# A change to a kernel

A Trainium2 kernel in raw Bass. Each change is traced through the code before it is run; then its result is given, and at the end why.

## The inputs

From the reference program:

~~~python
kernel_name = 'mk_metaformer_d1_conv_nchw384_r4_bbacc4'
~~~

The reference program's inputs, by name, type and shape:

~~~text
x: float32 [4, 96, 56, 56]
L0_conv_xl: float32 [1]
L0_conv_qkv_w: float32 [288, 96]
L0_conv_proj_w: float32 [96, 96]
L0_conv_proj_b: float32 [96]
L0_ffn_gate_w: float32 [96, 4]
L0_ffn_gate_b: float32 [4]
L0_ffn_w1: float32 [4, 96, 384]
L0_ffn_b1: float32 [4, 384]
L0_ffn_w2: float32 [4, 384, 96]
L0_ffn_b2: float32 [4, 96]
~~~

## The kernel

This version passes the check below. Parts that the changes do not touch are left out, as marked.

~~~python
from contextlib import ExitStack
import numpy as np
import concourse.bass as bass
from concourse import mybir
F32 = mybir.dt.float32
F16 = mybir.dt.float16
ALU = mybir.AluOpType
ACT = mybir.ActivationFunctionType
AX = mybir.AxisListType
B, C, H, W = 4, 96, 56, 56
SP = 8
G = H // SP
GP = G + 2
N = G * G
K9 = 3 * GP
PT = 2 * W
TU = SP * W // PT
UT = TU * PT
U = B * G
T = G * TU
IMG = H * W
TOK = B * IMG
HEADS = 8
HD = C // HEADS
E = 4
HID = 4 * C
CH = HID // 128
CB = C + 1
WS = 64.0
BANK = 512
ZONE = 32
NEG = -1.0e30
def constants():
    p = np.arange(128)
    cell = (p % W) // SP + 1
    col = np.arange(GP)
    near = np.where(np.abs(col[None] - cell[:, None]) <= 1, 0.0, NEG)
    e = np.arange(E)
    below = np.tile((e[None, :] < e[:, None]).reshape(1, E * E), (128, 1))
    rank = np.tile((e - 1.5)[None], (128, 1))
    table = np.concatenate([np.eye(128), np.tile(near, (1, 3)), below, rank], axis=1)
    inner = np.zeros((GP, GP))
    inner[1:-1, 1:-1] = 1.0
    row = np.tile(np.concatenate([inner.reshape(-1), np.zeros(9)]), (1, B))
    return table.astype(np.float32), row.astype(np.float32)
AW = GP * GP + 9
def build(nc, x, xtok, table, inner, wqkv, wproj, bproj, gate_w, gate_b, w1, b1, w2, b2, gates, out):
    with ExitStack() as ctx:
        def sb(name, shape, dt=F32):
            return ctx.enter_context(nc.sbuf_tensor(name, shape, dt))
        def sem(name):
            return ctx.enter_context(nc.semaphore(name))
# ... lines 53 to 63 left out
        wproj_sb = sb("wproj_sb", [CB, C])
        gate_hl = sb("gate_hl", [CB, 2 * E], F16)
        w1_hi = sb("w1_hi", [CB, E * HID], F16)
        w1_lo = sb("w1_lo", [CB, E * HID], F16)
        w2_hi = sb("w2_hi", [128, E * CH, C], F16)
        w2_lo = sb("w2_lo", [128, E * CH, C], F16)
        b2_sb = sb("b2_sb", [C, E])
        gate_st = sb("gate_st", [CB, E])
        xt = sb("xt", [PT, 2, T, CB])
        xm = xt[:, 1, :, 0:C]
        x16 = xt[:, 0, :, :].rearrange("p t c -> p (t c)").bitcast(F16)[:, 0:2 * T * C].rearrange(
            "p (t h c) -> p t h c", h=2, c=C)
        st = sb("st", [PT, T, 6])
        mom = sb("mom", [PT, 5, T])
        rstd = sb("rstd", [PT, T])
        minus_half = sb("minus_half", [PT, 1])
        sf = sb("sf", [C, GP * GP])
        sf16 = sb("sf16", [C, 2, GP * GP], F16)
        aff = sb("aff", [PT, T, K9])
        affs = sb("affs", [PT, 2, T])
        aff16 = sb("aff16", [PT, T, 3 * ZONE], F16)
        affT = sb("affT", [3 * ZONE, TOK], F16)
        sft = sb("sft", [CB, B * N])
        zeros = sb("zeros", [PT, CB])
        sftT = sb("sftT", [N, B, C])
        srec = sb("srec", [N, B])
        sfn = sb("sfn", [C, B, N])
        xnC = sb("xnC", [C, 2, IMG], F16)
        qk = xnC[0:HD, :, :].rearrange("p h n -> p (h n)").bitcast(F32)
        q = qk[:, 0:HEADS * B * N].rearrange("p (h n) -> p h n", h=HEADS)
        k = qk[:, HEADS * B * N:2 * HEADS * B * N].rearrange("p (h n) -> p h n", h=HEADS)
# ... lines 95 to 105 left out
        STAGED = 2 * E * (HID + CH * C)
        big = sb("big", [128, max(8 * CH * UT, STAGED + 2 * T * CB)], F16)
        w1_st = big[0:CB, 0:2 * E * HID].bitcast(F32)
        w2_st = big[:, 2 * E * HID:2 * E * HID + 2 * E * CH * C].bitcast(F32)
        prob = big[0:N, 0:2 * B * HEADS * N].bitcast(F32).rearrange("p (b h n) -> p b h n", b=B, h=HEADS)
        probT = big[0:N, 2 * B * HEADS * N:4 * B * HEADS * N].bitcast(F32).rearrange(
            "p (b h n) -> p b h n", b=B, h=HEADS)
        images = [xt[:, 0, :, :], xt[:, 1, :, :],
                  big[0:PT, STAGED:STAGED + 2 * T * CB].bitcast(F32).rearrange("p (t c) -> p t c", c=CB)]
        HW_ = CH * UT
        h32 = [big[:, 2 * i * HW_:2 * (i + 1) * HW_].bitcast(F32).rearrange("p (c n) -> p c n", c=CH)
               for i in range(2)]
        hh = [big[:, (4 + i) * HW_:(5 + i) * HW_].rearrange("p (c n) -> p c n", c=CH) for i in range(2)]
        hl = [big[:, (6 + i) * HW_:(7 + i) * HW_].rearrange("p (c n) -> p c n", c=CH) for i in range(2)]
        gb = [sb(f"gb{i}", [C, E, UT]) for i in range(3)]
        res = [sb(f"res{i}", [C, UT]) for i in range(3)]
        acc = [sb(f"acc{i}", [C, UT]) for i in range(2)]
        ps = ctx.enter_context(nc.psum_tensor("ps", [128, 8, BANK], F32))
        names = """consts_in xa_in0 xa_in1 xa_in2 xb_in0 xb_in1 xb_in2 xm_in0 xm_in1 init_done pool_init weights_ready weights_step zeros_step
            moments_ready rstd_ready xn_ready sf_ready xnC_done
            hi_ready lo_ready grid_step logits_done shifted exp_ready aff_ready aff_hi aff_lo sft_done sft_ready affT_done affT_ready
            attn_pe attn_dve attn_act attn_step so_hi so_lo norm1_step norm3_step
            side_done side_read x2_ready x2_hi x2_lo xhl_ready gate_shifted gate_exp gate_ready gT_copied gates_out
            z_done hh_ready h_ready hl_ready y_done y_read sum_done unit_in0 unit_in1 unit_in2
            out_stored0 out_stored1 out_stored2""".split()
        S = {n: sem(n) for n in names}
        N_CONST = 11
        N_POOL = 5
        CUT = 4
        def image(b):
            return images[b % 3]
        LOGITS, SUPER = (0, 1, 5, 6), 7
        def turn_order():
            for b in range(B + 1):
                if b < B:
                    for r in range(G):
                        yield "xn", b, r
                if b > 0:
                    for r in range(G):
                        yield "aff", b - 1, r
        turns = list(turn_order())
        def turn_bank(kind, b, r):
            return 2 + turns.index((kind, b, r)) % 3
        def turn_before(kind, b, r):
            n = turns.index((kind, b, r))
            return turns[n - 3] if n >= 3 else None
        block = ctx.enter_context(nc.Block())
        def rowcols(b, r):
            return bass.ds(b * IMG + r * UT, UT)
        SIDE, Y = 7, 6
        PIX, MEAN, SCALE, TURN, GATE, GT = 2, 9, 11, 13, 20, 26
        early = {PIX + r: ("pix", r) for r in range(G)} | {TURN + r: ("turn", r) for r in range(G)}
        early |= {GATE: ("gate", 0), GT: ("gT", 0)}
        SLOTS = G * E
# ... lines 160 to 166 left out
        def visit(b, kind, r):
            if isinstance(b, int) and b == -1:
                return alone.index((kind, r))
            if isinstance(b, int) and b == B - 1:
                return len(alone) + (B - 1) * len(order) + r
            return b * len(order) + (len(alone) + order.index((kind, r)))
        def banks_of(b):
            n = BANK // C
            return (2 * b, range(0, n)), (2 * b + 1, range(n, G))
        def buf(r):
            return r % 2 if r < G - 1 else 2
        def uses(b, r):
            return b * 3 + (r // 2 + 1) if r < G - 1 else b + 1
        @block.sync
        def _(sp):
            def load_phase1(b):
                for part, t0, t1 in (("a", 0, CUT * TU), ("b", CUT * TU, T)):
                    sp.dma_start(image(b)[:, t0:t1, 0:C], xtok[:, b, t0:t1, :]
                                 ).then_inc(S[f"x{part}_in{b % 3}"], 16)
            load_phase1(0)
            for dst, src in ((tab[:], table), (wqkv_sb[:], wqkv), (wproj_sb[0:C, :], wproj),
                             (wproj_sb[C:CB, :], bproj), (gate_st[0:C, :], gate_w), (gate_st[C:CB, :], gate_b)):
                sp.dma_start(dst, src).then_inc(S["consts_in"], 16)
            load_phase1(1)
            for dst, src in ((w1_st[0:C, :], w1), (w1_st[C:CB, :], b1), (w2_st, w2), (b2_sb[:], b2)):
                sp.dma_start(dst, src).then_inc(S["consts_in"], 16)
            sp.wait_ge(S["init_done"], 1)
            sp.dma_start(aoT[C:CB, :, :], inner.rearrange("o (b n) -> o b n", b=B)).then_inc(S["consts_in"], 16)
            load_phase1(2)
            for b in range(3, B):
                sp.wait_ge(S["sft_done"], b - 2)
                load_phase1(b)
            def load_unit(b, r, with_gates=True):
                k_ = buf(r)
                sp.dma_start(res[k_][:], x[:, rowcols(b, r)]).then_inc(S[f"unit_in{k_}"], 16)
                sp.dma_start(gb[k_][:], gates[:, rowcols(b, r)].unsqueeze(0).to_broadcast([C, E, UT])
                             ).then_inc(S[f"unit_in{k_}"], 16)
            def store_unit(b, r):
                k_ = buf(r)
                sp.wait_ge(S["sum_done"], b * SLOTS + ((r + 1) * E + 2))
                sp.dma_start(out[:, rowcols(b, r)], res[k_][:]).then_inc(S[f"out_stored{k_}"], 16)
                sp.wait_ge(S[f"out_stored{k_}"], uses(b, r) * 16)
            sp.wait_ge(S["gates_out"], 16)
            for r in (0, 1, G - 1):
                load_unit(0, r)
            with sp.Fori(0, B - 1) as b:
                for r in range(G):
                    store_unit(b, r)
                    if r < 4:
                        load_unit(b, r + 2)
                    else:
                        if r == 4:
                            sp.wait_ge(S["gates_out"], b * 16 + 32)
                        load_unit(b + 1, r - 4 if r < G - 1 else r)
            for r in range(G):
                store_unit(B - 1, r)
                if r < 4:
                    load_unit(B - 1, r + 2)
        @block.gpsimd
        def _(pool):
            pool.memset(minus_half[:], -0.5).then_inc(S["pool_init"], 1)
            pool.wait_ge(S["pool_init"], 1)
            def inverse_deviation(n):
                pool.wait_ge(S["moments_ready"], n + 1)
                pool.tensor_tensor(rstd[:], mom[:, 4, :], minus_half[:].to_broadcast([PT, T]),
                                   ALU.pow).then_inc(S["rstd_ready"], 1)
            inverse_deviation(0)
            for n, (what, value) in enumerate(((xt[:, :, :, C:CB], 1.0), (images[2][:, :, C:CB], 1.0),
                                               (xhl[C:CB, 0, :], 1.0), (xhl[C:CB, 1, :], 0.0))):
                pool.memset(what, value).then_inc(S["pool_init"], 1)
                pool.wait_ge(S["pool_init"], n + 2)
            for n in range(1, B + 1):
                inverse_deviation(n)
            def high_part(img, r):
                pool.wait_ge(S["x2_ready"], img * G + (r + 1))
                pool.tensor_tensor(x16[:, r * TU:(r + 1) * TU, 0, :], xm[:, r * TU:(r + 1) * TU, :],
                                   zeros[:, 0:C].unsqueeze(1).to_broadcast([PT, TU, C]), ALU.add
                                   ).then_inc(S["x2_hi"], 1)
                pool.wait_ge(S["x2_hi"], img * G + (r + 1))
            for r in range(G):
                high_part(0, r)
            def add_experts(b, last):
                for r in range(G):
                    for e in range(E):
                        if not last and r * E + e == MEAN:
                            inverse_deviation(b + (B + 1))
                        if not last and 0 <= r * E + e - SCALE - 1 < G:
                            high_part(b + 1, r * E + e - SCALE - 1)
                        n = b * SLOTS + (r * E + e)
                        pool.wait_ge(S["y_read"], n + 2)
                        pool.wait_ge(S["sum_done"], n + 2)
                        pool.tensor_tensor(res[buf(r)][:], res[buf(r)][:], acc[e % 2][:], ALU.add
                                           ).then_inc(S["sum_done"], 1)
            with pool.Fori(0, B - 1) as b:
                add_experts(b, False)
            add_experts(B - 1, True)
        @block.scalar
        def _(act):
            act.wait_ge(S["init_done"], 1)
            def channel_major(b):
                for r in range(G):
                    act.wait_ge(S["xnC_done"], b * G + r + 1)
                    act.copy(xnC[:, 0, r * UT:(r + 1) * UT], ps[0:C, turn_bank("xn", b, r), 0:UT]
                             ).then_inc(S["hi_ready"], 1)
            channel_major(0)
            for b in range(B):
                act.wait_ge(S["shifted"], b + 1)
                act.activation(aff[:], aff[:], ACT.Exp, scale=float(C) ** -0.5 / (SP * SP)).then_inc(S["exp_ready"], 1)
                if b + 1 < B:
                    channel_major(b + 1)
                act.wait_ge(S["aff_ready"], b + 1)
                for zone in (0, 2):
                    act.copy(aff16[:, :, zone * ZONE:zone * ZONE + K9], aff[:]).then_inc(S["aff_hi"], 1)
                for r in range(G):
                    act.wait_ge(S["affT_done"], b * G + r + 1)
                    act.copy(affT[:, rowcols(b, r)], ps[0:3 * ZONE, turn_bank("aff", b, r), 0:UT // 2].bitcast(F16)
                             ).then_inc(S["affT_ready"], 1)
            act.wait_ge(S["attn_pe"], 3)
            act.copy(k.rearrange("p (a h) n -> p a (h n)", h=2), ps[0:HD, 4:8, 0:2 * B * N]
                     ).then_inc(S["attn_act"], 1)
            act.wait_ge(S["attn_dve"], 5)
            act.activation(prob, prob, ACT.Exp, scale=float(HD) ** -0.5).then_inc(S["attn_act"], 1)
            for b in range(B):
                act.wait_ge(S["attn_pe"], 9 + b)
                for bank, rows in banks_of(b):
                    ins = act.copy(so[0:ZONE, b * G + rows[0]:b * G + rows[-1] + 1, :],
                                   ps[0:ZONE, bank, 0:len(rows) * C].rearrange("p (n c) -> p n c", c=C))
                ins.then_inc(S["so_hi"], 1)
                act.wait_ge(S["so_hi"], 2 * b + 1)
                act.copy(so[ZONE:2 * ZONE, b * G:(b + 1) * G, :], so[0:ZONE, b * G:(b + 1) * G, :]
                         ).then_inc(S["so_hi"], 1)
            def side(b, slot, img):
                r = slot - TURN
                if 0 <= r < G:
                    n = visit(b, "turn", r)
                    act.wait_ge(S["side_done"], n + 1)
                    act.copy(xhl[0:C, :, rowcols(img, r)],
                             ps[0:C, SIDE, 0:UT].bitcast(F16).rearrange("p (h n) -> p h n", h=2)
                             ).then_inc(S["side_read"], 1)
                if slot == GATE + 1:
                    act.wait_ge(S["gate_shifted"], img + 1)
                    act.activation(gl[:], gl[:], ACT.Exp, scale=1.0 / WS).then_inc(S["gate_exp"], 1)
                if slot == GT:
                    n = visit(b, "gT", 0)
                    act.wait_ge(S["side_done"], n + 1)
                    act.copy(gT[:], ps[0:T * E, SIDE, 0:PT]).then_inc(S["side_read"], 1)
                    act.wait_ge(S["side_read"], n + 1)
                    act.dma_start(gates[:, bass.ds(img * IMG, IMG)].rearrange("e (t p) -> t e p", p=PT),
                                  gT[:]).then_inc(S["gates_out"], 16)
            def hidden(i, e):
                z = ps[:, CH * (e % 2):CH * (e % 2) + CH, 0:UT]
                act.wait_ge(S["z_done"], i + 1)
                act.wait_ge(S["y_done"], i)
                act.activation(hh[e % 2], z, ACT.Gelu, scale=1.0 / WS).then_inc(S["hh_ready"], 1)
                act.activation(h32[e % 2], z, ACT.Gelu, scale=1.0 / WS).then_inc(S["h_ready"], 1)
            def load_image(img):
                for part, (t0, t1) in enumerate(((0, CUT * TU), (CUT * TU, T))):
                    act.dma_start(xm[:, t0:t1, :], xtok[:, bass.ds(img, 1), t0:t1, :].rearrange(
                        "p o t c -> p (o t) c")).then_inc(S[f"xm_in{part}"], 16)
# ... lines 326 to 329 left out
            act.wait_ge(S["z_done"], 1)
            act.activation(hh[0], ps[:, 0:CH, 0:UT], ACT.Gelu, scale=1.0 / WS).then_inc(S["hh_ready"], 1)
            act.activation(h32[0], ps[:, 0:CH, 0:UT], ACT.Gelu, scale=1.0 / WS).then_inc(S["h_ready"], 1)
            with act.Fori(0, B - 1) as b:
                act.wait_ge(S["x2_lo"], b * G + G)
# ... lines 335 to 341 left out
        def _(dve):
            class Steps:
                def __init__(self, name):
                    self.sem, self.base, self.n = S[name], 0, 0
                def image(self, b, per):
                    assert self.n in (0, per), self.n
                    self.base, self.n = b * per, 0
                def mark(self, ins):
                    ins.then_inc(self.sem, 1)
                    self.n += 1
                def settle(self):
                    dve.wait_ge(self.sem, self.base + self.n)
                def link(self, ins):
                    self.mark(ins)
                    self.settle()
            s = Steps("zeros_step")
            s.mark(dve.memset(sf[:], 0.0))
            s.mark(dve.memset(sf16[:], 0.0))
            s.mark(dve.memset(zeros[:], 0.0))
            s.mark(dve.memset(aff16[:], 0.0))
            s.mark(dve.memset(so[:], 0.0))
            for n, (name, start) in enumerate((("y_done", 1), ("y_read", 1), ("h_ready", 1), ("sum_done", 2))):
                dve.memset(asm[:, 0, n:n + 1], 0.0).then_inc(S[name], start)
            s.settle()
            dve.memset(aoT[:], 0.0).then_inc(S["init_done"], 1)
            def moments(s, eps):
                me, mo, qe, qo = (st[:, :, i] for i in (1, 4, 2, 5))
                s.mark(dve.tensor_tensor(mom[:, 1, :], me, mo, ALU.subtract))
                s.mark(dve.tensor_tensor(mom[:, 0, :], me, mo, ALU.add))
                s.link(dve.tensor_tensor(mom[:, 2, :], qe, qo, ALU.add))
                s.mark(dve.scalar_tensor_tensor(out=mom[:, 3, :], in0=mom[:, 1, :], scalar=0.25,
                                                in1=mom[:, 1, :], op0=ALU.mult, op1=ALU.mult))
                s.mark(dve.tensor_scalar(mom[:, 0, :], mom[:, 0, :], 0.5, None, ALU.mult))
                s.link(dve.tensor_scalar(mom[:, 2, :], mom[:, 2, :], 1.0 / C, eps, ALU.mult, ALU.add))
                dve.tensor_tensor(mom[:, 4, :], mom[:, 3, :], mom[:, 2, :], ALU.add).then_inc(
                    S["moments_ready"], 1)
            def per_token(v, t0, t1):
                return v[:, t0:t1].unsqueeze(2).to_broadcast([PT, t1 - t0, C])
            def centre(img, r0, r1):
                t0, t1 = r0 * TU, r1 * TU
                return dve.tensor_tensor(img[:, t0:t1, :], img[:, t0:t1, :], per_token(mom[:, 0, :], t0, t1),
                                         ALU.subtract)
            def scale(img, r, ready):
                t0, t1 = r * TU, (r + 1) * TU
                dve.tensor_tensor(img[:, t0:t1, :], img[:, t0:t1, :], per_token(rstd, t0, t1), ALU.mult
                                  ).then_inc(ready, 1)
            def split_weights():
                s = Steps("weights_step")
                dve.wait_ge(S["consts_in"], 16 * N_CONST)
                s.mark(dve.tensor_copy(ident16[:], ident))
                for hi, lo, src in ((gate_hl[:, 0:E], gate_hl[:, E:2 * E], gate_st[:]),
                                    (w1_hi[:], w1_lo[:], w1_st),
                                    (w2_hi[:].rearrange("p a c -> p (a c)"),
                                     w2_lo[:].rearrange("p a c -> p (a c)"), w2_st)):
                    s.link(dve.tensor_scalar(hi, src, WS, None, ALU.mult))
                    s.mark(dve.scalar_tensor_tensor(out=lo, in0=src, scalar=WS, in1=hi, op0=ALU.mult,
                                                    op1=ALU.subtract))
                s.settle()
                dve.tensor_scalar(b2_sb[:], b2_sb[:], WS, None, ALU.mult).then_inc(S["weights_ready"], 1)
                dve.wait_ge(S["weights_ready"], 1)
            s = Steps("norm1_step")
            def statistics(b):
                for part, t0, t1 in (("a", 0, CUT * TU), ("b", CUT * TU, T)):
                    dve.wait_ge(S[f"x{part}_in{b % 3}"], 16 * (b // 3 + 1))
                    for t in range(t0, t1):
                        ins = dve.bn_stats(st[:, t, :], image(b)[:, t, 0:C])
                s.link(ins)
                moments(s, 1e-6)
                dve.wait_ge(S["moments_ready"], b + 1)
                s.mark(centre(image(b)[:, :, 0:C], 0, G))
            def finish_norm(b):
                s.settle()
                dve.wait_ge(S["rstd_ready"], b + 1)
                for r in range(G):
                    scale(image(b)[:, :, 0:C], r, S["xn_ready"])
            def channels(b):
                grid = Steps("grid_step")
                grid.base = b
                for r in range(G):
                    z = ps[0:C, turn_bank("xn", b, r), 0:UT]
                    dve.wait_ge(S["hi_ready"], b * G + r + 1)
                    dve.tensor_tensor(xnC[:, 1, r * UT:(r + 1) * UT], z, xnC[:, 0, r * UT:(r + 1) * UT],
                                      ALU.subtract)
                    dve.tensor_reduce(sf[:, (r + 1) * GP + 1:(r + 1) * GP + 1 + G],
                                      z.rearrange("p (i j s) -> p j i s", i=SP, s=SP), AX.XY, ALU.add
                                      ).then_inc(S["lo_ready"], 1)
                dve.wait_ge(S["lo_ready"], b * G + G)
                inner_rows = slice(GP, GP * (G + 1))
                grid.link(dve.tensor_copy(sf16[:, 0, inner_rows], sf[:, inner_rows]))
                dve.tensor_tensor(sf16[:, 1, inner_rows], sf[:, inner_rows], sf16[:, 0, inner_rows], ALU.subtract
                                  ).then_inc(S["sf_ready"], 1)
            statistics(0)
            finish_norm(0)
            channels(0)
            for b in range(B):
                if b + 1 < B:
                    statistics(b + 1)
                if b == 0:
                    split_weights()
                dve.wait_ge(S["logits_done"], b + 1)
                if b > 0:
                    dve.wait_ge(S["aff_hi"], 2 * b)
                    dve.wait_ge(S["aff_lo"], b)
                for half in range(2):
                    for n, bank in enumerate(LOGITS):
                        t0, t1 = n * 2 * TU, min((n + 1) * 2 * TU, T)
                        tiles = aff[:, t0:t1, :]
                        z = ps[0:PT, bank, 0:(t1 - t0) * 2 * K9].rearrange("p (t h n) -> p t h n", h=2, n=K9)
                        s.mark(dve.tensor_tensor(
                            tiles, z[:, :, half, :],
                            near[0:PT, :].unsqueeze(1).to_broadcast([PT, t1 - t0, K9]) if half == 0 else tiles,
                            ALU.add))
                    s.settle()
                s.link(dve.tensor_reduce(affs[:, 0, :], aff[:], AX.X, ALU.max))
                dve.tensor_tensor(aff[:], aff[:], affs[:, 0, :].unsqueeze(2).to_broadcast([PT, T, K9]),
                                  ALU.subtract).then_inc(S["shifted"], 1)
                if b + 1 < B:
                    finish_norm(b + 1)
                dve.wait_ge(S["exp_ready"], b + 1)
                s.link(dve.tensor_reduce(affs[:, 1, :], aff[:], AX.X, ALU.add))
                s.link(dve.reciprocal(affs[:, 1, :], affs[:, 1, :]))
                dve.tensor_tensor(aff[:], aff[:], affs[:, 1, :].unsqueeze(2).to_broadcast([PT, T, K9]),
                                  ALU.mult).then_inc(S["aff_ready"], 1)
                if b + 1 < B:
                    channels(b + 1)
                dve.wait_ge(S["aff_ready"], b + 1)
                dve.wait_ge(S["aff_hi"], b * 2 + 1)
                dve.tensor_tensor(aff16[:, :, ZONE:ZONE + K9], aff[:], aff16[:, :, 0:K9],
                                  ALU.subtract).then_inc(S["aff_lo"], 1)
                dve.wait_ge(S["sft_done"], b + 1)
                dve.tensor_copy(sft[:, bass.ds(b * N, N)].rearrange("p (i j) -> p i j", j=G),
                                ps[0:CB, 7, 0:GP * GP].rearrange("p (i j) -> p i j", j=GP)[:, 1:G + 1, 1:G + 1]
                                ).then_inc(S["sft_ready"], 1)
            s = Steps("attn_step")
            def grid(bank, rows, cols, n):
                return ps[0:rows, bank, 0:n * cols].rearrange("p (b c) -> p b c", b=n)
            dve.wait_ge(S["attn_pe"], 1)
            sT = grid(0, N, CB, B)
            s.link(dve.tensor_scalar(srec[:], sT[:, :, C], 1e-12, None, ALU.add))
            s.link(dve.reciprocal(srec[:], srec[:]))
            dve.tensor_tensor(sftT[:], sT[:, :, 0:C], srec[:].unsqueeze(2).to_broadcast([N, B, C]),
                              ALU.mult).then_inc(S["attn_dve"], 1)
            dve.wait_ge(S["attn_pe"], 2)
            dve.tensor_copy(sfn[:], grid(1, C, N, B)).then_inc(S["attn_dve"], 1)
            dve.wait_ge(S["attn_pe"], 3)
            dve.tensor_copy(q.rearrange("p (a h) n -> p a (h n)", h=2), ps[0:HD, 0:4, 0:2 * B * N]
                            ).then_inc(S["attn_dve"], 1)
            dve.wait_ge(S["attn_pe"], 4)
            dve.tensor_copy(vT[:], grid(0, N, C, B)).then_inc(S["attn_dve"], 1)
            dve.wait_ge(S["attn_pe"], 5)
            sc = ps[0:N, 4:8, 0:HEADS * N].rearrange("p b (h n) -> p b h n", h=HEADS)
            def stat(i):
                return asm[:, i, :].rearrange("p (b h) -> p b h", b=B)
            s.link(dve.tensor_reduce(stat(0), sc, AX.X, ALU.max))
            dve.tensor_tensor(prob, sc, stat(0).unsqueeze(3).to_broadcast([N, B, HEADS, N]),
                              ALU.subtract).then_inc(S["attn_dve"], 1)
            dve.wait_ge(S["attn_act"], 2)
            s.link(dve.tensor_reduce(stat(1), prob, AX.X, ALU.add))
            s.link(dve.reciprocal(asm[:, 2, :], asm[:, 1, :]))
            dve.wait_ge(S["attn_pe"], 6)
# ... lines 502 to 504 left out
            dve.tensor_tensor(ao[:].rearrange("p b (h d) -> p (b h) d", h=HEADS),
                              ps[0:N, 4, 0:B * C].rearrange("p (g d) -> p g d", d=HD),
                              asm[:, 2, :].unsqueeze(2).to_broadcast([N, B * HEADS, HD]),
                              ALU.mult).then_inc(S["attn_dve"], 1)
            dve.wait_ge(S["attn_pe"], 8)
            for b in range(B):
# ... lines 511 to 514 left out
            for b in range(B):
                dve.wait_ge(S["so_hi"], 2 * b + 1)
                for bank, rows in banks_of(b):
                    units = slice(b * G + rows[0], b * G + rows[-1] + 1)
                    ins = dve.tensor_tensor(so[2 * ZONE:3 * ZONE, units, :],
                                            ps[0:ZONE, bank, 0:len(rows) * C].rearrange("p (n c) -> p n c", c=C),
                                            so[0:ZONE, units, :], ALU.subtract)
                ins.then_inc(S["so_lo"], 1)
            s = Steps("norm3_step")
            PER = 24
            def side_first(b, slot, img):
                r = slot - PIX
                if 0 <= r < G:
                    if r == 0:
                        s.image(img, PER)
                    if r in (0, CUT):
                        dve.wait_ge(S[f"xm_in{r // CUT}"], img * 16 + 16)
                    dve.wait_ge(S["side_done"], visit(b, "pix", r) + 1)
                    rows = xm[:, r * TU:(r + 1) * TU, :]
                    dve.tensor_tensor(rows, rows, ps[0:PT, SIDE, 0:TU * C].rearrange("p (t c) -> p t c", c=C),
                                      ALU.add).then_inc(S["side_read"], 1)
            def side_last(b, slot, img):
                r = slot - PIX
                if 0 <= r < G:
                    dve.wait_ge(S["side_read"], visit(b, "pix", r) + 1)
                    for t in range(r * TU, (r + 1) * TU):
                        ins = dve.bn_stats(st[:, t, :], xm[:, t, :])
                    if r == G - 1:
                        s.link(ins)
                if slot == MEAN:
                    moments(s, 1e-5)
                    dve.wait_ge(S["moments_ready"], img + (B + 1))
                for k_, (r0, r1) in enumerate(((0, 2), (2, 4), (4, G))):
                    if slot == MEAN + k_:
                        s.mark(centre(xm, r0, r1))
                r = slot - SCALE
                if 0 <= r < G:
                    if r == 0:
                        s.settle()
                        dve.wait_ge(S["rstd_ready"], img + (B + 1))
                    scale(xm, r, S["x2_ready"])
                r = slot - SCALE - 1
                if 0 <= r < G:
                    dve.wait_ge(S["x2_hi"], img * G + (r + 1))
                    dve.wait_ge(S["x2_ready"], img * G + (r + 1))
                    rows = slice(r * TU, (r + 1) * TU)
                    dve.tensor_tensor(x16[:, rows, 1, :], xm[:, rows, :], x16[:, rows, 0, :], ALU.subtract
                                      ).then_inc(S["x2_lo"], 1)
                if slot == GATE + 1:
# ... lines 564 to 572 left out
            def over_experts(v):
                return v.unsqueeze(2).to_broadcast([PT, T, E])
            def gate_logits(b, img):
                n = visit(b, "gate", 0)
                dve.wait_ge(S["side_done"], n + 1)
                dve.tensor_reduce(gl[:], ps[0:PT, SIDE, 0:2 * T * E].rearrange("p (t h e) -> p t e h", h=2, e=E),
                                  AX.X, ALU.add).then_inc(S["side_read"], 1)
                dve.wait_ge(S["side_read"], n + 1)
                s.link(dve.tensor_reduce(gs[:, 0, :], gl[:], AX.X, ALU.max))
                dve.tensor_tensor(gl[:], gl[:], over_experts(gs[:, 0, :]), ALU.subtract
                                  ).then_inc(S["gate_shifted"], 1)
            pair = gc[:].rearrange("p t (e j) -> p t e j", e=E)
            def gate_probabilities(img):
                dve.wait_ge(S["gate_exp"], img + 1)
                s.link(dve.tensor_reduce(gs[:, 1, :], gl[:], AX.X, ALU.add))
                s.link(dve.reciprocal(gs[:, 1, :], gs[:, 1, :]))
                s.link(dve.tensor_tensor(gl[:], gl[:], over_experts(gs[:, 1, :]), ALU.mult))
            def gate_pairs():
                s.link(dve.tensor_tensor(pair, gl[:].unsqueeze(2).to_broadcast([PT, T, E, E]),
                                         gl[:].unsqueeze(3).to_broadcast([PT, T, E, E]), ALU.is_ge))
                s.link(dve.tensor_tensor(gc[:], gc[:], below[0:PT, :].unsqueeze(1).to_broadcast([PT, T, E * E]),
                                         ALU.mult))
            def gate_ranks():
                s.mark(dve.tensor_reduce(ga[:, 0, :, :], pair, AX.X, ALU.add))
                s.link(dve.tensor_reduce(ga[:, 1, :, :], gc[:].rearrange("p t (e j) -> p t j e", e=E), AX.X,
                                         ALU.add))
                s.link(dve.tensor_tensor(ga[:, 0, :, :], ga[:, 0, :, :], ga[:, 1, :, :], ALU.subtract))
            def gate_chosen():
                s.link(dve.tensor_tensor(ga[:, 0, :, :], ga[:, 0, :, :],
                                         rankmax[0:PT, :].unsqueeze(1).to_broadcast([PT, T, E]), ALU.is_lt))
                s.link(dve.tensor_tensor(gl[:], gl[:], ga[:, 0, :, :], ALU.mult))
            def gate_weights():
                s.link(dve.tensor_reduce(gs[:, 2, :], gl[:], AX.X, ALU.add))
                s.link(dve.tensor_scalar(gs[:, 2, :], gs[:, 2, :], WS, WS * 1e-9, ALU.mult, ALU.add))
                s.link(dve.reciprocal(gs[:, 2, :], gs[:, 2, :]))
                dve.tensor_tensor(gl[:], gl[:], over_experts(gs[:, 2, :]), ALU.mult
                                  ).then_inc(S["gate_ready"], 1)
            def low_part(i, e):
                dve.wait_ge(S["h_ready"], i + 2)
                dve.tensor_tensor(hl[e % 2], h32[e % 2], hh[e % 2], ALU.subtract).then_inc(S["hl_ready"], 1)
            def residual(b, r):
                dve.wait_ge(S[f"unit_in{buf(r)}"], uses(b, r) * 32)
                dve.wait_ge(S["side_done"], visit(b, "res", r) + 1)
                dve.tensor_tensor(res[buf(r)][:], res[buf(r)][:], ps[0:C, SIDE, 0:UT], ALU.add
                                  ).then_inc(S["side_read"], 1)
            def weigh(i, r, e):
                dve.wait_ge(S["y_done"], i + 2)
                dve.wait_ge(S["sum_done"], i + 1)
                dve.scalar_tensor_tensor(out=acc[e % 2][:], in0=ps[0:C, Y, 0:UT], scalar=b2_sb[:, e:e + 1],
                                         in1=gb[buf(r)][:, e, :], op0=ALU.add, op1=ALU.mult
                                         ).then_inc(S["y_read"], 1)
            def experts(b, last):
# ... lines 625 to 642 left out
            with dve.Fori(0, B - 1) as b:
                experts(b, False)
            s.image(0, PER)
            experts(B - 1, True)
        @block.tensor
        def _(pe):
            pe.wait_ge(S["consts_in"], 16 * N_CONST)
            def free_bank(kind, b, r):
                before = turn_before(kind, b, r)
                if before is not None:
                    kind0, b0, r0 = before
                    pe.wait_ge(S["lo_ready" if kind0 == "xn" else "affT_ready"], b0 * G + r0 + 1)
            def channels(b):
                for r in range(G):
                    pe.wait_ge(S["xn_ready"], b * G + r + 1)
                    free_bank("xn", b, r)
                    for j in range(TU):
                        ins = pe.transpose(ps[0:C, turn_bank("xn", b, r), j * PT:(j + 1) * PT],
                                           image(b)[:, r * TU + j, 0:C], ident[0:PT, 0:PT])
                    ins.then_inc(S["xnC_done"], 1)
            def logits(b):
                pe.wait_ge(S["sf_ready"], b + 1)
                for r in range(G):
                    for j in range(TU):
                        t = r % 2 * TU + j
                        c0 = r * UT + j * PT
                        for half in range(2):
                            ins = pe.matmul(ps[0:PT, LOGITS[r // 2], t * 2 * K9:(t + 1) * 2 * K9],
                                            xnC[:, half, c0:c0 + PT], sf16[:, :, r * GP:r * GP + K9],
                                            start=(half == 0), stop=(half == 1))
                ins.then_inc(S["logits_done"], 1)
            channels(0)
            logits(0)
            for b in range(B):
                if b + 1 < B:
                    channels(b + 1)
                pe.wait_ge(S["aff_ready"], b + 1)
                pe.wait_ge(S["pool_init"], N_POOL)
# ... lines 681 to 785 left out
            def residual(b, r):
                pe.wait_ge(S["side_read"], visit(b, "res", r))
                pe.matmul(ps[0:C, SIDE, 0:UT], so[:, bass.ds(b * G + r, 1), :].rearrange("p o c -> p (o c)"),
                          affT[:, rowcols(b, r)], start=True, stop=True).then_inc(S["side_done"], 1)
            def first_layer(b, r, e):
                for c in range(CH):
                    w0 = e * HID + c * 128
                    for n, (ww, half) in enumerate(((w1_hi, 0), (w1_hi, 1), (w1_lo, 0))):
                        ins = pe.matmul(ps[:, CH * (e % 2) + c, 0:UT], ww[:, w0:w0 + 128],
                                        xhl[:, half, rowcols(b, r)], start=(n == 0), stop=(n == 2))
                ins.then_inc(S["z_done"], 1)
            def second_layer(i, e):
                y = ps[0:C, Y, 0:UT]
                pe.wait_ge(S["y_read"], i + 1)
                pe.wait_ge(S["hh_ready"], i + 1)
                for c in range(CH):
                    pe.matmul(y, w2_hi[:, e * CH + c, :], hh[e % 2][:, c, :], start=(c == 0), stop=False)
                    pe.matmul(y, w2_lo[:, e * CH + c, :], hh[e % 2][:, c, :], start=False, stop=False)
                pe.wait_ge(S["hl_ready"], i + 1)
                for c in range(CH):
                    ins = pe.matmul(y, w2_hi[:, e * CH + c, :], hl[e % 2][:, c, :], start=False,
                                    stop=(c == CH - 1))
                ins.then_inc(S["y_done"], 1)
# ... lines 809 to 829 left out
def kernel(x, L0_conv_xl, L0_conv_qkv_w, L0_conv_proj_w, L0_conv_proj_b, L0_ffn_gate_w, L0_ffn_gate_b, L0_ffn_w1,
# ... lines 831 to 833 left out
    def lay(a):
        return np.ascontiguousarray(np.asarray(a))
# ... lines 836 to 853 left out
    args = [nc.dram_tensor(n, a.shape, mybir.dt.from_np(a.dtype), kind="ExternalInput").ap()
            for n, a in arrays.items()]
    gates = nc.dram_tensor("gates", [E, TOK], F32, kind="Internal").ap()
    out = nc.dram_tensor("out", [C, TOK], F32, kind="ExternalOutput").ap()
# ... lines 858 to 861 left out
~~~

## The check

Each version is built for the chip and then run in the instruction-level simulator with its race detector on. The run must end, and the outputs must be finite and agree with the reference within bounds. A version can fail by a data race, a semaphore race, a deadlock, NaN or inf, wrong values, a read of memory that it has not written, or a refusal by the build. The simulator fills memory that was never written with NaN and refuses most reads of bytes that still belong to an earlier tile. The race detector takes semaphore waits and drains, with what follows from them, as order. Queue order serves between TensorE's matmuls and transposes, except in the row-tile case below; on another engine it does not order a compute instruction's write after an earlier compute instruction's read, whatever the distance. It also counts as data races, when nothing orders them, two engines on one PSUM bank and 32-partition quadrant, reads included; two matmuls from different row tiles of one tiling mode into one bank and quadrant; and two Pool instructions in which different Q7 cores both read or both write the same 16 partitions, the cores being counted from each operand's start partition. A wait on an engine's compute instruction covers its earlier compute instructions. Most reads of SBUF or PSUM bytes last written under another tensor's name are refused, padding included.

## Change 1, to the kernel above

~~~diff
--- before.py
+++ after.py
@@ -76,6 +76,7 @@
         st = sb("st", [PT, T, 6])
         mom = sb("mom", [PT, 5, T])
         rstd = sb("rstd", [PT, T])
+        shift = sb("shift", [PT, T])
         minus_half = sb("minus_half", [PT, 1])
         sf = sb("sf", [C, GP * GP])
         sf16 = sb("sf16", [C, 2, GP * GP], F16)
@@ -122,7 +123,7 @@
         acc = [sb(f"acc{i}", [C, UT]) for i in range(2)]
         ps = ctx.enter_context(nc.psum_tensor("ps", [128, 8, BANK], F32))
         names = """consts_in xa_in0 xa_in1 xa_in2 xb_in0 xb_in1 xb_in2 xm_in0 xm_in1 init_done pool_init weights_ready weights_step zeros_step
-            moments_ready rstd_ready xn_ready sf_ready xnC_done
+            moments_ready rstd_ready shift_ready xn_ready sf_ready xnC_done
             hi_ready lo_ready grid_step logits_done shifted exp_ready aff_ready aff_hi aff_lo sft_done sft_ready affT_done affT_ready
             attn_pe attn_dve attn_act attn_step so_hi so_lo norm1_step norm3_step
             side_done side_read x2_ready x2_hi x2_lo xhl_ready gate_shifted gate_exp gate_ready gT_copied gates_out
@@ -230,13 +231,20 @@
                 pool.wait_ge(S["moments_ready"], n + 1)
                 pool.tensor_tensor(rstd[:], mom[:, 4, :], minus_half[:].to_broadcast([PT, T]),
                                    ALU.pow).then_inc(S["rstd_ready"], 1)
+            def norm_shift(n):
+                pool.wait_ge(S["rstd_ready"], n + 1)
+                pool.tensor_tensor(shift[:], mom[:, 0, :], rstd[:], ALU.mult).then_inc(S["shift_ready"], 1)
+                pool.wait_ge(S["shift_ready"], n + 1)
             inverse_deviation(0)
+            norm_shift(0)
             for n, (what, value) in enumerate(((xt[:, :, :, C:CB], 1.0), (images[2][:, :, C:CB], 1.0),
                                                (xhl[C:CB, 0, :], 1.0), (xhl[C:CB, 1, :], 0.0))):
                 pool.memset(what, value).then_inc(S["pool_init"], 1)
                 pool.wait_ge(S["pool_init"], n + 2)
             for n in range(1, B + 1):
                 inverse_deviation(n)
+                if n < B:
+                    norm_shift(n)
             def high_part(img, r):
                 pool.wait_ge(S["x2_ready"], img * G + (r + 1))
                 pool.tensor_tensor(x16[:, r * TU:(r + 1) * TU, 0, :], xm[:, r * TU:(r + 1) * TU, :],
@@ -263,20 +271,41 @@
         @block.scalar
         def _(act):
             act.wait_ge(S["init_done"], 1)
-            def channel_major(b):
-                for r in range(G):
-                    act.wait_ge(S["xnC_done"], b * G + r + 1)
-                    act.copy(xnC[:, 0, r * UT:(r + 1) * UT], ps[0:C, turn_bank("xn", b, r), 0:UT]
-                             ).then_inc(S["hi_ready"], 1)
-            channel_major(0)
-            for b in range(B):
+            def normalise(b, r):
+                act.wait_ge(S["shift_ready"], b + 1)
+                act.wait_ge(S["rstd_ready"], b + 1)
+                for t in range(r * TU, (r + 1) * TU):
+                    tokens = image(b)[:, t, 0:C]
+                    ins = act.activation(tokens, tokens, ACT.Identity, bias=shift[:, t:t + 1],
+                                         scale=rstd[:, t:t + 1])
+                ins.then_inc(S["xn_ready"], 1)
+            def high_part(b, r):
+                act.wait_ge(S["xnC_done"], b * G + r + 1)
+                act.copy(xnC[:, 0, r * UT:(r + 1) * UT], ps[0:C, turn_bank("xn", b, r), 0:UT]
+                         ).then_inc(S["hi_ready"], 1)
+            for r in range(G):
+                normalise(0, r)
+                if r > 0:
+                    high_part(0, r - 1)
+            high_part(0, G - 1)
+            for r in range(G):
+                normalise(1, r)
+            for b in range(B):
+                if b + 1 < B:
+                    for r in range(3):
+                        high_part(b + 1, r)
                 act.wait_ge(S["shifted"], b + 1)
-                act.activation(aff[:], aff[:], ACT.Exp, scale=float(C) ** -0.5 / (SP * SP)).then_inc(S["exp_ready"], 1)
+                act.activation(aff[:], aff[:], ACT.Exp, scale=float(C) ** -0.5 / (SP * SP)
+                               ).then_inc(S["exp_ready"], 1)
                 if b + 1 < B:
-                    channel_major(b + 1)
+                    for r in range(3, G):
+                        high_part(b + 1, r)
                 act.wait_ge(S["aff_ready"], b + 1)
                 for zone in (0, 2):
                     act.copy(aff16[:, :, zone * ZONE:zone * ZONE + K9], aff[:]).then_inc(S["aff_hi"], 1)
+                if b + 2 < B:
+                    for r in range(G):
+                        normalise(b + 2, r)
                 for r in range(G):
                     act.wait_ge(S["affT_done"], b * G + r + 1)
                     act.copy(affT[:, rowcols(b, r)], ps[0:3 * ZONE, turn_bank("aff", b, r), 0:UT // 2].bitcast(F16)
@@ -371,7 +400,7 @@
                 s.link(dve.tensor_tensor(mom[:, 2, :], qe, qo, ALU.add))
                 s.mark(dve.scalar_tensor_tensor(out=mom[:, 3, :], in0=mom[:, 1, :], scalar=0.25,
                                                 in1=mom[:, 1, :], op0=ALU.mult, op1=ALU.mult))
-                s.mark(dve.tensor_scalar(mom[:, 0, :], mom[:, 0, :], 0.5, None, ALU.mult))
+                s.mark(dve.tensor_scalar(mom[:, 0, :], mom[:, 0, :], -0.5, None, ALU.mult))
                 s.link(dve.tensor_scalar(mom[:, 2, :], mom[:, 2, :], 1.0 / C, eps, ALU.mult, ALU.add))
                 dve.tensor_tensor(mom[:, 4, :], mom[:, 3, :], mom[:, 2, :], ALU.add).then_inc(
                     S["moments_ready"], 1)
@@ -380,7 +409,7 @@
             def centre(img, r0, r1):
                 t0, t1 = r0 * TU, r1 * TU
                 return dve.tensor_tensor(img[:, t0:t1, :], img[:, t0:t1, :], per_token(mom[:, 0, :], t0, t1),
-                                         ALU.subtract)
+                                         ALU.add)
             def scale(img, r, ready):
                 t0, t1 = r * TU, (r + 1) * TU
                 dve.tensor_tensor(img[:, t0:t1, :], img[:, t0:t1, :], per_token(rstd, t0, t1), ALU.mult
@@ -406,18 +435,11 @@
                     for t in range(t0, t1):
                         ins = dve.bn_stats(st[:, t, :], image(b)[:, t, 0:C])
                 s.link(ins)
+                if b > 0:
+                    dve.wait_ge(S["xn_ready"], b * G)
                 moments(s, 1e-6)
-                dve.wait_ge(S["moments_ready"], b + 1)
-                s.mark(centre(image(b)[:, :, 0:C], 0, G))
-            def finish_norm(b):
-                s.settle()
-                dve.wait_ge(S["rstd_ready"], b + 1)
-                for r in range(G):
-                    scale(image(b)[:, :, 0:C], r, S["xn_ready"])
-            def channels(b):
-                grid = Steps("grid_step")
-                grid.base = b
-                for r in range(G):
+            def channels(b, r0, r1):
+                for r in range(r0, r1):
                     z = ps[0:C, turn_bank("xn", b, r), 0:UT]
                     dve.wait_ge(S["hi_ready"], b * G + r + 1)
                     dve.tensor_tensor(xnC[:, 1, r * UT:(r + 1) * UT], z, xnC[:, 0, r * UT:(r + 1) * UT],
@@ -425,19 +447,20 @@
                     dve.tensor_reduce(sf[:, (r + 1) * GP + 1:(r + 1) * GP + 1 + G],
                                       z.rearrange("p (i j s) -> p j i s", i=SP, s=SP), AX.XY, ALU.add
                                       ).then_inc(S["lo_ready"], 1)
+            def cells(b):
+                grid = Steps("grid_step")
+                grid.base = b
                 dve.wait_ge(S["lo_ready"], b * G + G)
                 inner_rows = slice(GP, GP * (G + 1))
                 grid.link(dve.tensor_copy(sf16[:, 0, inner_rows], sf[:, inner_rows]))
                 dve.tensor_tensor(sf16[:, 1, inner_rows], sf[:, inner_rows], sf16[:, 0, inner_rows], ALU.subtract
                                   ).then_inc(S["sf_ready"], 1)
             statistics(0)
-            finish_norm(0)
-            channels(0)
-            for b in range(B):
-                if b + 1 < B:
-                    statistics(b + 1)
-                if b == 0:
-                    split_weights()
+            statistics(1)
+            channels(0, 0, G)
+            cells(0)
+            split_weights()
+            for b in range(B):
                 dve.wait_ge(S["logits_done"], b + 1)
                 if b > 0:
                     dve.wait_ge(S["aff_hi"], 2 * b)
@@ -456,18 +479,21 @@
                 dve.tensor_tensor(aff[:], aff[:], affs[:, 0, :].unsqueeze(2).to_broadcast([PT, T, K9]),
                                   ALU.subtract).then_inc(S["shifted"], 1)
                 if b + 1 < B:
-                    finish_norm(b + 1)
+                    channels(b + 1, 0, 3)
                 dve.wait_ge(S["exp_ready"], b + 1)
                 s.link(dve.tensor_reduce(affs[:, 1, :], aff[:], AX.X, ALU.add))
                 s.link(dve.reciprocal(affs[:, 1, :], affs[:, 1, :]))
                 dve.tensor_tensor(aff[:], aff[:], affs[:, 1, :].unsqueeze(2).to_broadcast([PT, T, K9]),
                                   ALU.mult).then_inc(S["aff_ready"], 1)
                 if b + 1 < B:
-                    channels(b + 1)
+                    channels(b + 1, 3, G)
+                    cells(b + 1)
                 dve.wait_ge(S["aff_ready"], b + 1)
                 dve.wait_ge(S["aff_hi"], b * 2 + 1)
                 dve.tensor_tensor(aff16[:, :, ZONE:ZONE + K9], aff[:], aff16[:, :, 0:K9],
                                   ALU.subtract).then_inc(S["aff_lo"], 1)
+                if b + 2 < B:
+                    statistics(b + 2)
                 dve.wait_ge(S["sft_done"], b + 1)
                 dve.tensor_copy(sft[:, bass.ds(b * N, N)].rearrange("p (i j) -> p i j", j=G),
                                 ps[0:CB, 7, 0:GP * GP].rearrange("p (i j) -> p i j", j=GP)[:, 1:G + 1, 1:G + 1]
~~~

### Trace

1. The diff in order.
- Adds SBUF `shift` [PT, T] and semaphore `shift_ready`.
- Pool: `norm_shift(n)` writes `shift` from `mom[:, 0, :]` and `rstd`, for n = 0..3.
- ACT: `channel_major` is replaced by `normalise(b, r)` (in-place Identity on `image(b)`, increments `xn_ready`) and `high_part(b, r)` (bank `turn_bank("xn", b, r)` to `xnC`, increments `hi_ready`). The loop order changes.
- DVE `moments`: the mean in `mom[:, 0, :]` becomes negative, and `centre` adds.
- DVE `statistics`: gains `wait_ge(xn_ready, b * G)` and loses its `moments_ready` wait and its centring. `finish_norm` is removed.
- DVE: `channels(b, r0, r1)` and `cells(b)` are split. The start order becomes `statistics(0)`, `statistics(1)`, `channels(0, 0, G)`, `cells(0)`, `split_weights()`. Inside the loop `statistics(b + 2)` comes after `aff_lo`.

2. Space and operands. `shift` is 28 × ... by shape: T = G * TU = 7 * 4 = 28 fp32, or 112 bytes per partition, which is small growth. `bias=shift[:, t:t + 1]` and `scale=rstd[:, t:t + 1]` are [112, 1] fp32 in SBUF, and the Trainium skill's ScalarE page allows per-partition pointers for both. Pool works only on SBUF tensors here. These operands are legal.

3. Arithmetic. `mom[:, 0, :]` is -0.5 * (me + mo) = -mean. `shift` = -mean * rstd. Identity gives x * rstd - mean * rstd, which is (x - mean) * rstd. The later user, `centre(xm, r0, r1)`, adds -mean, and `mom[:, 3, :]` depends on the squared difference only. Both uses agree with the new sign.

4. Does Pool read `mom[:, 0, :]` and `rstd` after they are written? The -0.5 scaling is marked before `s.link` of `mom[:, 2, :]`, so it is settled before the instruction that increments `moments_ready`. `inverse_deviation(0)` waits `moments_ready >= 1`, and `norm_shift(0)` waits `rstd_ready >= 1`. ACT waits `shift_ready >= 1` and `rstd_ready >= 1`. Every first read has a writer before it.

5. Does losing `dve.wait_ge(S["moments_ready"], b + 1)` leave `mom` open? `moments` of image 1 would rewrite `mom[:, 1]` and `mom[:, 0]` while Pool may still read them. The new `wait_ge(S["xn_ready"], 7)` stands in front. Seven increments need ACT to have passed `shift_ready >= 1`, which needs `norm_shift(0)` done, which needs `moments_ready >= 1`. So the wait covers the mom reads, `rstd` reads and `shift` reads. The data question closes, but the wait itself now needs a producer that can reach 7.

6. `bn_stats` of image 1 writes `st` before that wait. The readers of `st` in `moments` of image 0 are the first three instructions, settled by the first `s.link`. In-place writes of `image(0)` on ACT come after `bn_stats` of image 0, through `s.link(ins)` and `moments_ready`. These are ordered.

7. Who increments `xn_ready` now? Only `normalise`, once per row group. The old increments by `scale(image(b)..., r, S["xn_ready"])` went with `finish_norm`. The remaining `scale` call uses `x2_ready`. ACT's first loop is run by hand:
- r = 0: `normalise(0, 0)`, `xn_ready` = 1.
- r = 1: `normalise(0, 1)` = 2, then `high_part(0, 0)` waits `xnC_done >= 1`.
- r = 2: = 3, then `high_part(0, 1)` waits for 2.
- r = 3: = 4, then `high_part(0, 2)` waits for 3.
- r = 4: = 5, then `high_part(0, 3)` waits `xnC_done >= 4`.
- r = 5 and r = 6, which would give 6 and 7, come behind that wait.

8. Can PE give `xnC_done` = 4 by then? PE `channels(0)` runs after `consts_in`, whose DMAs depend only on `init_done`. For r = 0, 1, 2 the turns are indices 0, 1, 2 on banks 2, 3, 4, and `turn_before` returns None, so `xnC_done` reaches 3. For r = 3 the turn index is 3, on bank 2 again. `turn_before` gives `turns[0]` = ("xn", 0, 0), so `free_bank` executes `pe.wait_ge(S["lo_ready"], 1)` before the transposes. `xnC_done` = 4 therefore needs `lo_ready` >= 1.

9. Can DVE give `lo_ready` = 1 by then? `lo_ready` is incremented only by the `tensor_reduce` in `channels(b, r0, r1)`. The start-up presets cover `y_done`, `y_read`, `h_ready` and `sum_done`, not this one. The first `channels` call is `channels(0, 0, G)`, issued after `statistics(1)`. Inside `statistics(1)`, b > 0 holds, so DVE stops at `dve.wait_ge(S["xn_ready"], 7)`.

10. The cycle is closed. DVE waits for `xn_ready` 7 with the value at 5. ACT waits for `xnC_done` 4 with the value at 3. PE waits for `lo_ready` 1 with the value at 0. Pool passes its memsets and waits for `moments_ready` 2, which DVE has not issued. SP cannot help: its later load waits on `sft_done`. Could timing break it? No: each engine's stream fixes its order, and only three banks rotate, so no schedule delivers the fourth transpose group before a `lo_ready`.

11. Does a race surface before the stop? PE writes banks 2, 3 and 4. ACT reads each of them only after its `xnC_done`, while PE has moved to another bank. DVE has not touched PSUM. Pool's memset of `xt[:, :, :, C:CB]` touches column 96 only, while ACT and DVE use columns 0:C. `inverse_deviation(0)` and `norm_shift(0)` on Pool are separated by `rstd_ready`. No race is seen in that prefix.

12. Later places, briefly. `high_part(b + 1, 0)` overwrites `xnC` half 0 after an `xnC_done` that follows `logits(b)` in PE order, and the skill's TensorE page states that matmuls complete in program order. `statistics(2)` waits `xn_ready >= 14`, which `normalise(1, r)` gives before ACT's loop. `statistics(3)` waits for 21, which iteration 0 of ACT gives. `sf` is rewritten by `channels(1, 0, 3)` after `logits_done`, which follows `sf_ready`. These hold but are never reached.

13. Weighing. Values, operands and first reads hold. The three-way wait at the start (DVE on `xn_ready` 7, ACT on `xnC_done` 4, PE on `lo_ready` 1) is certain on every schedule and uses printed lines only. The partly omitted lines do not bear on it, since they lie after these points or outside these streams. The forecast is a hang during image 0.

Verdict before the run: it deadlocks (chance of passing: 2 in 100).

### Result

The version deadlocked.

~~~text
DeadlockException: Deadlock detected!
simulate(): machine quiescent with 28 timeline(s) still parked — deadlock:
  core 0 I-1387: parked on SemWait { wait: SyncWait { sync_type: semaphore, id: 117, ant_name: Some("xn_ready"), wait_mode: sem_ge_imm, wait_value: Some(7), wait_reg: None }, receive_overhead_ns: 7 }
  core 0 I-248: parked on SemWait { wait: SyncWait { sync_type: semaphore, id: 114, ant_name: Some("moments_ready"), wait_mode: sem_ge_imm, wait_value: Some(2), wait_reg: None }, receive_overhead_ns: 35 }
[cut]
~~~

## Trying a fix

Steps 7 to 10 of the trace found this fault. The message, cut after two entries, shows `xn_ready` awaited at 7, DVE's wait in `statistics(1)`, and `moments_ready` awaited at 2, Pool's wait behind it. `channels(0, 0, G)` has to run before `statistics(1)`.

~~~diff
--- before.py
+++ after.py
@@ -457,6 +457,6 @@
                                   ).then_inc(S["sf_ready"], 1)
             statistics(0)
+            channels(0, 0, G)
             statistics(1)
-            channels(0, 0, G)
             cells(0)
             split_weights()
~~~

DVE now raises `lo_ready` before it asks for `xn_ready` 7, so the three rotating banks are freed and ACT finishes image 0. ACT's `normalise(1, r)` still gets its moments, since `statistics(1)` waits for nothing that ACT issues later. Later images have their normalised rows before their channels, and the `xn_ready` wait still guards `mom`, `rstd` and `shift`. The risk left is a race in the loop or in left-out lines that the hang hid. Chance of passing: 88 in 100.

The patched version passed the check.

The run confirms that the streams finish once `channels(0, 0, G)` precedes the wait for 7; the patched version was not run on a chip. The swap cures the fault and adds no wait. That `channels(0, 0, G)` "has to run before `statistics(1)`" was too strict: `normalise(0, 6)` stands behind `high_part(0, 4)`, whose fifth `xnC_done` needs only `lo_ready` 2, so by the printed code `channels(0, 0, 2)` ahead of the wait would be enough (not run). It gives up a part of the change: `bn_stats` of image 1 no longer comes before the channel work of image 0. Another place to mend is ACT's first loop, by issuing all `normalise(0, r)` before any `high_part(0, r)`; no run tested that.

## Why change 1 failed

The rule comes from the code: each stream runs in order, so a wait may not stand ahead of the instructions that its own producers need to reach the awaited count, and no other printed line raises these semaphores.

Before the change DVE raised `xn_ready` itself in `finish_norm(0)` and ran `channels(0)` before `statistics(1)`, so, of the waits in front of its bank-freeing reads of image 0, only those for `hi_ready` depended on the banks, and ACT could reach these counts with the banks then free. A chip would hang too (not run); the Trainium skill's page on debugging hangs names unsatisfiable semaphore waits as a cause.

The trace in hindsight. The forecast of a hang was right, and by the real cause. Steps 7 to 10 decided it, and the recount agrees with them.

Step 5 is false in "`mom[:, 1]` and `mom[:, 0]` while Pool may still read them": Pool reads `mom[:, 0, :]` and `mom[:, 4, :]`, never `mom[:, 1, :]`. The hazard on `mom[:, 0, :]` and the closing wait stand.

Step 12 on `xnC` for later images rests partly on left-out PE lines. The deadlock left those later places untested in the failing version; the patched version ran them and passed. The trace named no second fault.

To carry over. When a change puts a wait for a whole image's count ahead of the code that drains a rotating set of banks, count how far the producer gets with the banks that are free (here three banks for seven groups, which let `xn_ready` reach 5). If that is short of the awaited count, check that the waiting engine is not the one that must free the next bank.
